# A change to a kernel

A Trainium2 kernel in raw Bass. Each change is traced through the code before it is run; then its result is given, and at the end why.

## The inputs

From the reference program:

~~~python
kernel_name = 'mk_gnn_preln_d2_gnn_r8_45eb65'
~~~

The reference program's inputs, by name, type and shape:

~~~text
x: float32 [12500, 64]
src: int32 [200000]
dst: int32 [200000]
edge_attr_64: float32 [200000, 64]
L0_gnn_W1l: float32 [64, 64]
L0_gnn_W1r: float32 [64, 64]
L0_gnn_b1: float32 [64]
L0_gnn_W2l: float32 [64, 64]
L0_gnn_W2r: float32 [64, 64]
L0_gnn_b2: float32 [64]
L1_gnn_W1: float32 [192, 64]
L1_gnn_b1: float32 [64]
L1_gnn_W2: float32 [64, 64]
L1_gnn_b2: float32 [64]
~~~

## The kernel

This version passes the check below. Parts that the changes do not touch are left out, as marked.

~~~python
from contextlib import ExitStack
import concourse.bass as bass
from concourse import mybir
P = 128
N = 12500
E = 200000
D = 64
D1 = D + 1
BT = 30
BE = BT * P
NB = -(-E // BE)
FULL = E // BE
REST = E - FULL * BE
W = P
W_SHIFT = 7
WINDOWS = N // W + 1
ROWS = WINDOWS * W
LAST = N - (WINDOWS - 1) * W
GW = 7
GROUPS = WINDOWS // GW
SW = 2 * W
SW_SHIFT = 8
SRC_WINDOWS = -(-N // SW)
GU = 7
NG = SRC_WINDOWS // GU
# ... lines 26 to 29 left out
FETCHED = 2
RB = 2
ET = 6
ES = BT // ET
SUB = ET * P
REST_P = REST // ET
REST_T = REST - REST_P * ET
LAG = 2
CH = 8
ZC = 1264
PT = 10
# ... lines 41 to 44 left out
PARTS = 3
# ... lines 46 to 54 left out
U32 = mybir.dt.uint32
# ... lines 56 to 58 left out
class Own:
    def __init__(self, nc, own, name):
        self.nc, self.own, self.name, self.all = nc, own, name, []
    def tmp(self, s, shape, dt=F32):
        return self.own.enter_context(self.nc.sbuf_tensor(f"{self.name}_{s}", shape, dt))
    def psum(self, s, shape, dt=F32):
        return self.own.enter_context(self.nc.psum_tensor(f"{self.name}_{s}", shape, dt))
    def sem(self, s):
        self.all.append(self.own.enter_context(self.nc.semaphore(f"{self.name}_{s}")))
        return self.all[-1]
    def clear(self):
        for sem in self.all:
            self.nc.gpsimd.sem_clear(sem)
    def sems(self, *names):
        return [self.sem(s) for s in names]
def several(n, make, s, *a):
    return [make(f"{s}{h}", *a) for h in range(n)]
def pair(make, s, *a):
    return several(2, make, s, *a)
def wait_alone(eng, sem, value):
    if not isinstance(value, int):
        value = eng.to_reg(value)
    eng.wait_ge(sem, 1)
    eng.wait_ge(sem, value)
def link(eng, ins, sem, value):
    ins.then_inc(sem, 1)
    eng.wait_ge(sem, value)
# ... lines 86 to 104 left out
def norm_vector(dve, k, s, part_ready, between=None):
    n = WINDOWS // s.parts
    for i in range(s.parts):
# ... lines 108 to 110 left out
        dve.scalar_tensor_tensor(k.centred[:, part, :], wide(s.sum[:, part], 2, [P, n, D]), -1.0 / D, k.x[:, part, :],
                                 ALU.mult, ALU.add).then_inc(s.centred, 1)
# ... lines 113 to 119 left out
    dve.tensor_scalar(s.var[:], s.var[:], 1.0 / D, EPS, ALU.mult, ALU.add).then_inc(s.var_ready, 1)
# ... lines 121 to 135 left out
class Norm:
    def __init__(self, k, o):
        self.parts = 7
        self.square = k.own
        self.sum, self.var, self.root, self.rough, self.fix = (o.tmp(t, [P, WINDOWS]) for t in ("sum", "var", "root", "rough", "fix"))
        self.step, self.centred, self.squared, self.var_ready, self.root_ready = o.sems("step", "centred", "squared", "var_ready", "root_ready")
def constants(nc, ctx, k):
    def sb(name, shape, dt=F32):
        return ctx.enter_context(nc.sbuf_tensor(name, shape, dt))
    def dram(name, shape, dt=F32):
        return nc.dram_tensor(name, shape, dt).ap()
    def sem(name):
        return ctx.enter_context(nc.semaphore(name))
    k.got_landed = several(NG, sem, "got_landed")
    k.missed_landed = {name: [sem(f"{name}_{what}_landed") for what in ("got", "other", "attr")] for name in ("missed1", "missed2", "missed3")}
# ... lines 151 to 153 left out
    k.iota = sb("iota", [P, SW])
    k.iota_b, k.nodes_b = sb("iota_b", [P, P], BF16), sb("nodes_b", [P, SW], BF16)
# ... lines 156 to 162 left out
    k.edge_attr_w = sb("edge_attr_w", [P, 2, D])
# ... lines 164 to 166 left out
    k.block_row = sb("block_row", [1, (1 + ES) * NB], I32)
    k.extra = sb("extra", [1, 1], I32)
    k.first_row = sb("first_row", [P, NG, FETCHED])
    k.place = sb("place", [P, NB, BT], U16)
    k.slot_src = sb("slot_src", [P, NB, SRC_WINDOWS], BF16)
    k.slot_dst = sb("slot_dst", [P, NB, SRC_WINDOWS], BF16)
    k.x = sb("x", [P, WINDOWS, D])
    k.rstd = sb("rstd", [P, WINDOWS])
    k.inv_count = sb("inv_count", [P, WINDOWS])
    k.acc = sb("acc", [P, WINDOWS + 2, D1])
# ... lines 177 to 183 stand in the diff
    k.sorted = dram("sorted_edges", [RB * RING_ROWS, D])
def setup(nc, k, io):
    with ExitStack() as own:
        o = Own(nc, own, "setup")
        norm_own = Own(nc, own, "norm0")
        norm = Norm(k, norm_own)
        spare = k.parts[0:NB].rearrange("q w i d -> q (w i d)").bitcast(F32)
        ids = [spare[:, 0:BE].bitcast(I32), k.acc[0:NB].rearrange("q w d -> q (w d)")[:, 0:BE].bitcast(I32)]
# ... lines 192 to 198 stand in the diff
        lowest, beyond = (o.tmp(s, [NB, ES], I32) for s in ("lowest", "beyond"))
        offset_i, reach_i = o.tmp("offset_i", [P, NB], I32), o.tmp("reach_i", [P, NB, ES], I32)
        reach = o.tmp("reach", [P, NB, ES])
        w_ps = o.psum("w_ps", [D, 8, D])
        ids_ps = pair(o.psum, "ids_ps", [P, AT, NB])
        tile_groups = [(t, min(t + AT, BT)) for t in range(0, BT, AT)]
        half = len(tile_groups)
        pieces = ((0,), (1, 2), (3, 4), (5, 6))
        x_landed = several(len(pieces), o.sem, "x_landed")
        ids_landed, ids_stored = ([o.sem(f"{s}_{what}") for s in ("src", "dst")] for what in ("landed", "stored"))
        cleared, ids_cleared, x_cleared, masks, w_landed, dst_float, src_float, relative, ids_turned, ids_kept = o.sems(
            "cleared", "ids_cleared", "x_cleared", "masks", "w_landed", "dst_float", "src_float", "relative", "ids_turned", "ids_kept")
        blocks_made, blocks_stored, offset_landed, row_landed, zeros_stored, w_turned, step, d_rows_made, d_rows_stored = o.sems(
# ... lines 212 to 216 left out
        def _(sp):
            most = NB // 16 * 16
            def load_ids(name, to, landed):
                for part in (slice(0, most), slice(most, FULL)):
                    sp.dma_start(to[part], io[name][part.start * BE:part.stop * BE].rearrange("(q e) -> q e", e=BE)).then_inc(landed, 16)
                sp.dma_start(to[FULL:NB, 0:REST], io[name][FULL * BE:E].rearrange("(q e) -> q e", q=1)).then_inc(landed, 16)
            def store(to, of, stored):
                for part in (slice(0, most), slice(most, FULL), slice(FULL, NB)):
                    sp.dma_start(to[part], of[part]).then_inc(stored, 16)
# ... lines 226 to 228 left out
            n = WINDOWS // norm.parts
# ... lines 230 to 239 left out
            for to, v in ((k.blocks[0], first), (k.blocks[1], offset), (k.pieces[0], lowest), (k.pieces[1], beyond)):
                sp.dma_start(to.rearrange("(q a) -> q a", q=NB), v[:]).then_inc(blocks_stored, 16)
            sp.wait_ge(blocks_stored, 16 * 4)
            sp.dma_start(offset_i[:], k.blocks[1:2, :].to_broadcast([P, NB])).then_inc(offset_landed, 16)
            sp.dma_start(reach_i[:].rearrange("p b j -> p (b j)"), k.pieces[1:2, :].to_broadcast([P, NB * ES])).then_inc(offset_landed, 16)
# ... lines 245 to 250 left out
            for stored in ids_stored:
                sp.wait_ge(stored, 16 * 3)
        @block.scalar
        def _(act):
            for i, name in enumerate(("L0_gnn_W1l", "L0_gnn_W1r", "L0_gnn_W2l", "L0_gnn_W2r")):
                act.dma_start(w_rows[:, i, :], io[name]).then_inc(w_landed, 16)
# ... lines 257 to 259 left out
            for to, name in ((k.conv_b[0], "L0_gnn_b1"), (k.conv_b[1], "L0_gnn_b2"), (k.edge_b1, "L1_gnn_b1")):
                act.dma_start(to[:], io[name].rearrange("(a d) -> a d", a=1).to_broadcast([P, D])).then_inc(w_landed, 16)
# ... lines 262 to 264 left out
            for i in range(2):
                act.dma_start(k.edge_attr_w[i * D:(i + 1) * D, i, :], w1[2 * D:3 * D, :]).then_inc(w_landed, 16)
            act.dma_start(windows_of_rows(k.b_table[ROWS:ROWS + SW, :]), zeros[:]).then_inc(zeros_stored, 16)
            def keep_ids(i):
                for g in range(i * half, (i + 1) * half):
                    t0, t1 = tile_groups[g % half]
                    to = (dst_f, src_i)[g // half]
# ... lines 272 to 300 left out
        def _(pe):
            pe.wait_ge(masks, 3)
            pe.wait_ge(w_landed, 16 * 13)
            for i in range(4):
                mm = pe.transpose(w_ps[:, i, :], w_rows[:, i, :], k.ident[0:D, 0:D])
            mm.then_inc(w_turned, 1)
            for g in range(2 * half):
# ... lines 308 to 314 left out
                for t in range(t0, t1):
                    mm = pe.transpose(ids_ps[g % 2][:, t - t0, :], ids_f[1 - g // half].rearrange("q (j p t) -> q j t p", j=ES, t=ET)[:, t // ET, t % ET, :],
                                      k.ident[0:NB, 0:NB])
                mm.then_inc(ids_turned, 1)
        @block.vector
        def _(dve):
            dve.memset(ids[1][32:NB, REST:], N).then_inc(ids_cleared, 1)
            dve.memset(ids[0][32:NB, REST:], NONE * SW).then_inc(ids_cleared, 1)
# ... lines 323 to 330 left out
            dve.sem_inc(cleared, 1)
# ... lines 332 to 334 left out
            link(dve, dve.tensor_reduce(lowest_f[:], dst.rearrange("q (j e) -> q j e", j=ES), AX, ALU.min), step, 2)
            link(dve, dve.tensor_reduce(least_f[:], lowest_f[:], AX, ALU.min), step, 3)
            dve.tensor_scalar(beyond_f[:], lowest_f[:], least_f[:, 0:1], None, ALU.subtract)
            dve.tensor_scalar(dst, dst, least_f[:, 0:1], 1.0, ALU.subtract, ALU.add).then_inc(relative, 1)
# ... lines 339 to 347 left out
            def keep_weights():
# ... lines 349 to 351 left out
                for to, mask in ((k.ident_b, k.ident), (k.before_b, ones)):
                    dve.tensor_copy(to[:], mask[:])
                dve.tensor_copy(k.iota_b[:], k.iota[:, 0:P])
                dve.tensor_scalar(k.nodes_b[:], k.iota[:], 1.0, None, ALU.add)
# ... lines 356 to 359 left out
            link(dve, dve.tensor_scalar(reach[:], reach_i[:], float(W), float(SW), ALU.add, ALU.min), step, 5)
            to = dst_f.rearrange("p b (j t) -> p (b j) t", j=ES)
            link(dve, dve.tensor_tensor(to, to, wide(reach[:].rearrange("p b j -> p (b j)"), 2, [P, NB * ES, ET]), ALU.is_gt), step, 6)
            dve.wait_ge(ids_kept, 2 * half)
            link(dve, dve.tensor_scalar(window_i[:], src_i[:], SW_SHIFT, None, ALU.arith_shift_right), step, 7)
            dve.scalar_tensor_tensor(k.src_window, dst_f, float(NONE), window_i[:], ALU.mult, ALU.add)
            link(dve, dve.tensor_scalar(src_i[:], src_i[:], SW - 1, None, ALU.bitwise_and), step, 8)
            dve.tensor_scalar(k.src_no, src_i[:], 1, None, ALU.add)
            dve.tensor_scalar(k.shift_to[:], offset_i[:], k.part_no[:, 0:1], None, ALU.add)
def project(nc, k, name, depth, weights, feed, relu, table, keep, steps=False, out=None, resident=False):
    with ExitStack() as own:
# ... lines 371 to 383 stand in the diff
            own.callback(o.clear)
# ... lines 385 to 391 stand in the diff
                    if n >= lag:
                        stage(g - lag, (h - lag) % 2, used + (h - lag) // 2, n if n == MANY else n - lag)
            in_rings(eng, GROUPS, 2, body, rounds=2)
            for late in range(1, 1 + max(lag for _, lag in stages)):
                for stage, lag in stages:
                    if lag >= late:
                        g = last + late - lag
                        stage(g, g % 2, g // 2, MANY)
        @block.vector
        def _(dve):
            def put(g, h, used, n):
                if n >= 2:
# ... lines 404 to 409 stand in the diff
                        dve.wait_ge(stored[h], 16 * used)
                    keep(dve, rows_ps[h][:, 0:GW, 0:cols], g, rows[h], step).then_inc(kept, 1)
                    return
                dve.wait_ge(first_ready, g + 1)
                dve.tensor_tensor(left[h][:], rows_ps[h][:, 0:GW, 0:D], rows_of(g, h)[:, :, 0, :], ALU.subtract)
                keep(dve, rows_ps[h][:, 0:GW, D:cols], g, None, step).then_inc(kept, 1)
            def third_part(g, h, used, n):
                dve.wait_ge(second_ready, g + 1)
                dve.tensor_tensor(rows_of(g, h)[:, :, 2, :], left[h][:], rows_of(g, h)[:, :, 1, :], ALU.subtract).then_inc(rows_ready, 1)
            if not split:
                staggered(dve, (put, 0), (take, 2))
            else:
                staggered(dve, (put, 0), (third_part, 3), (take, 2))
        @block.tensor
        def _(pe):
            def turn(g, h, used, n):
                wait_alone(pe, staged, g + 1)
                if n >= 2:
                    wait_alone(pe, h_t_ready, g - 1)
                for i in range(GW):
                    mm = pe.transpose(turn_ps[h][0:depth, i, :], stage[h][:, i, :], k.ident[:])
                mm.then_inc(turned, 1)
            def products(g, h, used, n):
                pe.wait_ge(h_t_ready, g + 1)
                if n >= 2:
                    pe.wait_ge(kept, g - 1)
                for i in range(GW):
                    mm = pe.matmul(rows_ps[h][:, i, 0:cols], h_t[h][:, i, :], weights[:], start=True, stop=True)
                mm.then_inc(product, 1)
            staggered(pe, (turn, 1), (products, 2))
        @block.scalar
        def _(act):
            def turn_back(g, h, used, n):
                act.wait_ge(turned, g + 1)
# ... lines 444 to 458 stand in the diff
        if stored is None:
            return
        @block.sync
# ... lines 462 to 473 stand in the diff
                for h in range(2):
                    body(2 * i + h, h, i, MANY)
            for g in (last - 1, last):
                body(g, g % 2, g // 2, MANY)
            for h in range(2):
                sp.wait_ge(stored[h], 16 * (GROUPS // 2) + (16 if out is not None and h == last % 2 else 0))
class Sorting:
    def __init__(self, k, o):
        self.k = k
        self.member, self.planes = o.tmp("member", [P, BT, SRC_COLS], BF16), o.tmp("planes", [P, BT, 2, SRC_COLS], BF16)
        self.number = pair(o.tmp, "number", [P, 3, BT, QUAD], BF16)
        self.earlier, self.tile_rows = o.tmp("earlier", [BT, SRC_WINDOWS], BF16), o.tmp("tile_rows", [BT, BT, P], BF16)
# ... lines 486 to 490 left out
        self.row = o.tmp("slot_row", [SRC_WINDOWS, P], BF16)
        self.count_ps, self.rank_ps, self.slot_ps = o.psum("count_ps", [P, 512]), o.psum("rank_ps", [P, 512]), o.psum("slot_ps", [P, 512])
        self.row_ps = o.psum("row_ps", [P, 1024], BF16)
        self.numbered, self.member_made, self.planes_made, self.counted, self.earlier_kept, self.ranked, self.ranks_kept, self.chosen_made = o.sems(
            "numbered", "member_made", "planes_made", "counted", "earlier_kept", "ranked", "ranks_kept", "chosen_made")
        self.rank_taken, self.rank_kept, self.rank_spread, self.hot_made, self.scattered, self.slots_taken, self.row_turned, self.row_made = o.sems(
            "rank_taken", "rank_kept", "rank_spread", "slot_hot_made", "scattered", "slots_taken", "row_turned", "row_made")
        self.tables_made, self.row_stored, self.missed_summed, self.step = o.sems("tables_made", "row_stored", "missed_summed", "sort_step")
    def spread_numbers(self, act, c, h, n):
        if n >= 2:
            wait_alone(act, self.planes_made, c - 1)
        act.copy(self.number[h][:].rearrange("p i t q -> p (i t) q"),
                 wide(self.k.numbers[:, bass.ds(c, 1)].rearrange("p c i t -> p (c i t)"), 2, [P, 3 * BT, QUAD])).then_inc(self.numbered, 1)
# ... lines 504 to 518 left out
    def count(self, pe, c, n):
# ... lines 520 to 522 left out
        for t in range(BT):
            mm = pe.matmul(self.count_ps[0:BT, 0:SRC_WINDOWS], self.k.later_tile[:, BT - 1 - t:2 * BT - 1 - t], self.member[:, t, 0:SRC_WINDOWS],
                           start=(t == 0), stop=(t == BT - 1))
        mm.then_inc(self.counted, 1)
    def keep_earlier(self, act, c, n):
# ... lines 528 to 530 left out
        act.copy(self.earlier[:], self.count_ps[0:BT, 0:SRC_WINDOWS]).then_inc(self.earlier_kept, 1)
    def prefix(self, pe, c, n, j):
# ... lines 533 to 539 left out
        to = self.rank_ps[:, 0:PT * SRC_WINDOWS].rearrange("p (t w) -> p t w", w=SRC_WINDOWS)
        pe.matmul(to, self.k.before_b[:], self.member[:, j * PT:(j + 1) * PT, 0:SRC_WINDOWS], start=True, stop=False, skip_group_check=True)
        for t in tiles:
            mm = pe.matmul(to[:, t - j * PT, :], self.tile_rows[:, t, :], self.earlier[:], start=False, stop=(t == tiles[-1]), skip_group_check=True)
        mm.then_inc(self.ranked, 1)
    def keep_ranks(self, act, c, n, j):
# ... lines 546 to 548 left out
        act.copy(self.ranks[:, j * PT:(j + 1) * PT, :].rearrange("p t w -> p (t w)"), self.rank_ps[:, 0:PT * SRC_WINDOWS]).then_inc(self.ranks_kept, 1)
# ... lines 550 to 552 left out
    def sum_chosen(self, dve, c, n):
# ... lines 554 to 556 left out
        dve.tensor_reduce(self.rank[:], self.ranks[:], AX, ALU.add).then_inc(self.rank_taken, 1)
    def keep_rank(self, act, c):
        wait_alone(act, self.rank_taken, c + 1)
        act.copy(self.rank_of[:, bass.ds(c, 1), :].rearrange("p c t -> p (c t)"), self.rank[:]).then_inc(self.rank_kept, 1)
# ... lines 561 to 571 left out
    def scatter(self, pe, c, n, j):
# ... lines 573 to 577 left out
        to = self.slot_ps[:, 0:2 * SRC_WINDOWS].rearrange("p (i w) -> p i w", i=2)
        for t in range(j * PT, (j + 1) * PT):
            mm = pe.matmul(to, self.hot[:, t, :], self.planes[:, t, :, 0:SRC_WINDOWS], start=(t == 0), stop=(t == BT - 1))
        if j == PIECES - 1:
            mm.then_inc(self.scattered, 1)
# ... lines 583 to 626 left out
def conv(nc, k, name, sorting):
    with ExitStack() as own:
        o = Own(nc, own, name)
        cols = D1 if sorting else D
# ... lines 631 to 638 left out
        rows = several(bufs, o.tmp, "rows", [P, 2, PARTS * D + 2], BF16)
# ... lines 640 to 644 left out
        rows_ps, sums = several(banks, o.psum, "rows_ps", [P, 512]), pair(o.psum, "sums", [P, 512])
        got, index = [o.tmp(f"got{g}", [P, n, PARTS * D + 2], BF16) for g, n in enumerate(fetched)], pair(o.tmp, "index", [P, NG, FETCHED], U32)
# ... lines 647 to 682 left out
        def _(sp):
# ... lines 684 to 693 left out
            if not sorting:
                sp.wait_ge(zero_made, 1)
                to = k.sorted.rearrange("(p r) d -> p (r d)", p=P)
# ... lines 697 to 738 left out
        def _(pe):
            def expand(b, h, n, i):
# ... lines 741 to 745 left out
                for u in range(u0, u1):
                    at = (u - u0) * PARTS * D
                    for v in range(2):
                        mm = pe.matmul(rows_ps[(bs * h + i) % banks][:, at:at + PARTS * D], hot_t[(h + g) % 2][:, v, u * P:(u + 1) * P],
                                       k.parts[:, 2 * (GU * g + u) + v].rearrange("p i d -> p (i d)"), start=(v == 0), stop=(v == 1))
                mm.then_inc(expanded, 1)
            def reduce(b, h, n, i):
# ... lines 753 to 761 left out
                for u, row in here:
                    for v in range(2):
                        mm = pe.matmul(sums[h][:, v * wide_cols:(v + 1) * wide_cols], hot_d[(h + g) % 2][:, u, v * P:(v + 1) * P], row,
# ... lines 765 to 767 left out
            def move(b, n):
# ... lines 769 to 771 left out
                to = [moved_ps[:, v * cols:(v + 2) * cols] for v in range(2)]
# ... lines 773 to 819 left out
        def _(act):
# ... lines 821 to 825 left out
            def take_dst(b, h, n):
# ... lines 827 to 831 left out
                if not sorting:
# ... lines 833 to 836 left out
                    act.copy(index[h][:], row_of[:, bass.ds(b, 1)].rearrange("p b g f -> p (b g) f")).then_inc(index_made, 1)
# ... lines 838 to 868 left out
        def _(dve):
# ... lines 870 to 872 left out
            def make_hot(b, h, n, g):
# ... lines 874 to 885 left out
                same_number(dve, hot_d[hot], k.nodes_b[:] if sorting else nodes_ps[:, 0:SW // 2].bitcast(BF16), dst_of[h], g).then_inc(hot_d_made, 1)
            def take(b, h, n):
# ... lines 888 to 892 left out
                dve.tensor_reduce(block_sum[:, :, 0:D], both[:, :, 0:PARTS * D].rearrange("p v (i d) -> p v d i", i=PARTS), AX, ALU.add).then_inc(summed, 1)
            def add(b, n):
# ... lines 895 to 899 left out
                dve.tensor_tensor(part, part, moved_ps[:, 0:3 * cols].rearrange("p (v d) -> p v d", v=3), ALU.add).then_inc(added, 1)
# ... lines 901 to 912 left out
            def second(b, h, n):
                m = n if n == MANY else n + 2
                for g in range(3, NG):
# ... lines 916 to 919 left out
                    if g == 4 and n >= 1:
                        add(b - 1, n if n == MANY else n - 1)
# ... lines 922 to 934 left out
            if not sorting:
                link(dve, dve.tensor_copy(nodes_ps[:, 0:SW // 2], k.nodes_b[:].bitcast(F32)), nodes_kept, 1)
                units = k.slot_src[:].rearrange("p b (g u) -> p b g u", u=GU)[:, :, :, GU - FETCHED:GU]
                dve.tensor_tensor(row_of[:], units, wide(k.first_row[:], 1, [P, NB, NG, FETCHED]), ALU.add).then_inc(rows_numbered, 1)
                make_hot(0, 0, 0, 0)
            in_turn(dve, first, second)
            take(NB - 1, (NB - 1) % 2, MANY)
            add(NB - 1, MANY)
            if sorting:
                s.count_missed(dve)
def sum_edges(nc, k, edge_attr):
    with ExitStack() as own:
# ... lines 947 to 954 stand in the diff
        totals = pair(o.tmp, "totals", [P, GU, D1])
        src_of = pair(o.tmp, "src_of", [P, SRC_WINDOWS, QUAD], BF16)
        attr_ps, rows_ps, nodes_ps = o.psum("attr_ps", [P, 4, P]), pair(o.psum, "rows_ps", [P, CH, D]), o.psum("nodes_ps", [P, 512])
        a_ps, sums = pair(o.psum, "a_ps", [P, CH, D]), pair(o.psum, "sums", [P, 512])
        attr_landed, dst_landed, b_landed, scattered = (several(ES, o.sem, s) for s in ("attr_landed", "dst_landed", "b_landed", "scattered"))
        edges_landed, row_landed = several(NG, o.sem, "edges_landed"), several(NG, o.sem, "row_landed")
        turned, attr_ready, hot_b_made, product, rows_ready, index_made = o.sems("turned", "attr_ready", "hot_b_made", "product", "rows_ready", "index_made")
        split, a_first, a_second, src_ready, rest_landed, nodes_kept = o.sems("split", "a_first", "a_second", "src_ready", "rest_landed", "nodes_kept")
        hot_t_made, expanded, totaled, totals_kept, hot_made, summed, added = o.sems(
# ... lines 964 to 966 left out
        def in_turn(eng, slot, step=None, blocks=2):
            def first(b, h, n):
                if step is not None:
# ... lines 970 to 995 left out
        def one_on(b, h, j):
            to = (b, h, j + 1) if j + 1 < ES else (b + 1, 1 - h, 0)
            return to if placed(to[0], to[2]) else None
        @block.sync
        def _(sp):
            last = edge_attr[FULL * BE:FULL * BE + REST_P * ET, :].rearrange("(p t) d -> p (t d)", t=ET)
            rest = edge_attr[FULL * BE + REST_P * ET:E, :].rearrange("(p t) d -> p (t d)", p=1)
            most = REST_P // 16 * 16
            def load(b, h, n, j):
                if n >= 1:
                    sp.wait_ge(turned, ES * (b - 1) + j + 1)
                if isinstance(b, int) and b == NB - 1:
                    sp.dma_start(attr[j][REST_P:REST_P + 1, 0:REST_T * D], rest).then_inc(rest_landed, 16)
                    sp.dma_start(attr[j][most:REST_P, :], last[most:REST_P, :]).then_inc(rest_landed, 16)
                    sp.wait_ge(rest_landed, 32)
                    sp.dma_start(attr[j][0:most, :], last[0:most, :]).then_inc(attr_landed[j], 16)
                else:
                    sp.dma_start(attr[j][:], edge_attr[0:FULL * BE, :].rearrange("(p t) d -> p (t d)", t=ET)[bass.ds((ES * b + j) * P, P), :]).then_inc(attr_landed[j], 16)
                if n >= 1:
                    sp.wait_ge(product, ES * (b - 1) + j + 1)
                least = sp.value_load(k.block_row[0:1, bass.ds(ES * b + (NB + j), 1)], min_val=0, max_val=N)
                sp.dma_start(b_win[j][:], k.b_table[bass.ds(least, P), :]).then_inc(b_landed[j], 16)
                if n >= 1:
                    sp.wait_ge(hot_b_made, ES * (b - 1) + j + 1)
                sp.dma_start(dst_row[j][:], k.dst_rows[bass.ds(b, 1), j * ET * P:(j + 1) * ET * P].to_broadcast([P, ET * P])).then_inc(dst_landed[j], 16)
            def take(b, h, n, j):
                at = b - LAG
                if j == 0:
                    for s in range(ES):
                        sp.wait_ge(scattered[s], 16 * ET * (at + (1 if placed(at, s) else 0)))
                sp.wait_ge(hot_t_made, NG * at + j + 1)
                sp.dma_start(slot_row[j][:], k.slot_rows[bass.ds(at, 1), j * GU * P:(j + 1) * GU * P].to_broadcast([P, GU * P])).then_inc(row_landed[j], 16)
                sp.wait_ge(totaled, NG * at + j + 1)
                sp.dma_start(edges[j][:], k.sorted[h * RING_ROWS:h * RING_ROWS + SLOTS, :].rearrange("(i w) d -> i w d", w=SRC_WINDOWS)[:, j * GU:(j + 1) * GU, :]).then_inc(edges_landed[j], 16)
            def slot(b, h, n, j):
                if j < ES and placed(b, j):
# ... lines 1032 to 1036 left out
        def _(pool):
            def slot(b, h, n, j):
                if j >= ES or not placed(b, j):
# ... lines 1040 to 1045 left out
                wait_alone(pool, rows_ready, ES * b + j + 1)
                used = REST_P + 1 if isinstance(b, int) and b == NB - 1 else P
                for t in range(ET):
                    at = j * ET + t
                    pool.indirect_dma_start(k.sorted, bass.IndirectOffsetOnAxis(ap=index[h][0:used, at:at + 1], axis=0), rows[j][0:used, t, :], None).then_inc(scattered[j], 16)
            in_turn(pool, slot)
            for s in range(ES):
                pool.wait_ge(scattered[s], 16 * ET * (NB if placed(NB - 1, s) else NB - 1))
        @block.tensor
        def _(pe):
            pe.sem_inc(expanded, 2)
            pe.sem_inc(summed, 4)
            def turn(b, h, n, j):
                q = ES * b + j
                pe.wait_ge(attr_landed[j], 16 * (b + 1))
                if n >= 1 or j >= 1:
                    pe.wait_ge(attr_ready, q)
                for i in range(ET // 2):
                    mm = pe.transpose(attr_ps[:, i, :], attr[j][:, i * P:(i + 1) * P], k.ident[:])
                mm.then_inc(turned, 1)
            def products(b, h, n, j):
                q = ES * b + j
                to = (h + j) % 2
# ... lines 1069 to 1082 stand in the diff
                pe.wait_ge(hot_t_made, number + 1 + NG)
                pe.wait_ge(totals_kept, number - 1 + NG + 1)
                for u in range(GU):
                    for v in range(2):
                        for i in range(PARTS):
                            mm = pe.matmul(a_ps[at][:, u, :], hot_t[at][:, v, u * P:(u + 1) * P], k.parts[:, 2 * (GU * j + u) + v, i, :],
                                           start=(v == 0 and i == 0), stop=(v == 1 and i == PARTS - 1))
                mm.then_inc(expanded, 1)
            def sum_up(b, g, at):
# ... lines 1092 to 1094 left out
                for w in range(2 * GU):
# ... lines 1096 to 1098 left out
                    to = sums[half][:, (w % GU) * D1:(w % GU + 1) * D1]
                    mm = pe.matmul(to, hot[at][:, u, v * P:(v + 1) * P], totals[at][:, u, :], start=True, stop=True, skip_group_check=True)
                    if w % GU == GU - 1:
                        mm.then_inc(summed, 1)
            def slot(b, h, n, j):
                if j < ES and placed(b, j):
                    if n == 0 and j == 0:
                        turn(0, 0, 0, 0)
                    if one_on(b, h, j) is not None:
# ... lines 1108 to 1119 left out
        def _(act):
            def turned_back(b, h, n, j):
                q = ES * b + j
                act.wait_ge(turned, q + 1)
                if n >= 1 or j >= 2:
                    act.wait_ge(product, q - 1)
                act.copy(attr_t[(h + j) % 2][:], attr_ps[:, 0:ET // 2, :]).then_inc(attr_ready, 1)
            def rest(b, h, n, j):
                q = ES * b + j
                act.wait_ge(product, q + 1)
                if n >= 1:
                    act.wait_ge(scattered[j], 16 * ET * b)
                act.copy(rows[j][:], rows_ps[(h + j) % 2][:, 0:ET, :]).then_inc(rows_ready, 1)
# ... lines 1133 to 1137 left out
            def split_first(i):
                part = slice(i * GW, (i + 1) * GW)
                act.copy(k.parts[:, part, 0, :], own_a[:, part, :]).then_inc(a_first, 1)
            def split_second(i):
                part = slice(i * GW, (i + 1) * GW)
                act.wait_ge(split, 2 * i + 1)
                act.copy(k.parts[:, part, 1, :], left[i % 2][:]).then_inc(a_second, 1)
            def step(b, h, n):
                at = b - LAG
                if n >= LAG and after(b, n, 0, 0)[0]:
                    wait_alone(act, hot_made, NG * at + 1)
                    act.copy(src_of[h][:], wide(k.slot_src[:, bass.ds(at, 1), :].rearrange("p b w -> p (b w)"), 2, [P, SRC_WINDOWS, QUAD])).then_inc(src_ready, 1)
# ... lines 1150 to 1169 left out
        def _(dve):
# ... lines 1171 to 1173 left out
            dve.sem_inc(totaled, NG)
            dve.sem_inc(hot_t_made, NG)
            dve.sem_inc(totals_kept, NG + 1)
            dve.sem_inc(hot_made, NG + 1)
            dve.sem_inc(added, 2)
            def make_hot_b(b, h, n, j):
                q = ES * b + j
                dve.wait_ge(dst_landed[j], 16 * (b + 1))
                if n >= 1 or j >= 2:
                    dve.wait_ge(product, q - 1)
                dve.tensor_scalar(hot_b[(h + j) % 2][:], dst_row[j][:], k.node_of[:, 0:1], None, ALU.is_equal).then_inc(hot_b_made, 1)
            def make_index(b, h, n):
                if n >= 2:
                    for s in range(ES):
                        dve.wait_ge(scattered[s], 16 * ET * (b - 1))
                dve.tensor_scalar(index[h][:], k.place[:, bass.ds(b, 1), :].rearrange("p b t -> p (b t)"), float(h * RING_ROWS), None, ALU.add).then_inc(index_made, 1)
            def split_rest(i):
                part = slice(i * GW, (i + 1) * GW)
                dve.wait_ge(a_first, i + 1)
                dve.tensor_tensor(left[i % 2][:], own_a[:, part, :], k.parts[:, part, 0, :], ALU.subtract).then_inc(split, 1)
                dve.wait_ge(a_second, i + 1)
                dve.tensor_tensor(k.parts[:, part, 2, :], left[i % 2][:], k.parts[:, part, 1, :], ALU.subtract).then_inc(split, 1)
# ... lines 1196 to 1202 left out
            def add_edges(b, g, at):
# ... lines 1204 to 1206 left out
                dve.tensor_tensor(a_ps[at][:, 0:GU, :], a_ps[at][:, 0:GU, :], edges[g][:], ALU.add).then_inc(totaled, 1)
            def make_hot(b, h, g, at):
# ... lines 1209 to 1212 left out
                same_number(dve, hot[at], nodes_ps[:, 0:SW // 2].bitcast(BF16), src_of[h], g).then_inc(hot_made, 1)
            def add_sums(b, g):
                number = NG * b + g
                for half in range(2):
# ... lines 1217 to 1219 left out
                    dve.tensor_tensor(part, part, sums[half][:, 0:GU * D1].rearrange("p (w d) -> p w d", d=D1), ALU.add).then_inc(added, 1)
# ... lines 1221 to 1223 left out
            def slot(b, h, n, j):
# ... lines 1225 to 1230 left out
                if j < ES and placed(b, j) and one_on(b, h, j) is not None:
# ... lines 1232 to 1243 left out
                if n == 1 and j == NG - 1:
                    dve.wait_ge(split, 2 * GROUPS)
# ... lines 1246 to 1251 left out
            for g in (NG - 2, NG - 1):
                add_sums(NB - 1, g)
def add_missed(nc, k, name, io, table, cols, edges):
    with ExitStack() as own:
        o = Own(nc, own, name)
        half, per_bank = SRC_WINDOWS, GU
        src_i, dst_i, key = (o.tmp(s, [P, BT], I32) for s in ("src_i", "dst_i", "key"))
# ... lines 1259 to 1265 stand in the diff
        attr_ps = o.psum("attr_ps", [P, 512])
        table_stored, tables_made, ids_landed, ids_taken, index_made = o.sems("table_stored", "tables_made", "ids_landed", "ids_taken", "index_made")
        got_landed, other_landed, attr_landed = k.missed_landed[name]
        rows_taken = o.sem("rows_taken")
        turned, attr_ready, attr_product, spread_made, product, cleared, added, counted, step = o.sems(
            "turned", "attr_ready", "attr_product", "spread_made", "product", "cleared", "added", "counted", "step")
        per_tile = 10
# ... lines 1273 to 1277 left out
        def _(sp):
            with missing(sp):
                sp.dma_start(windows_of_rows(table), k.parts[:].rearrange("p w i d -> p w (i d)")).then_inc(table_stored, 16)
                sp.wait_ge(table_stored, 16)
                with sp.Fori(0, 2) as part:
                    with sp.Fori(0, NB) as b:
                        sp.wait_ge(ids_taken, part * NB + b + 1)
                        for i, to in enumerate((src_i, dst_i)):
                            sp.dma_start(to[:].rearrange("p (j t) -> p j t", j=ES), k.ids[i, bass.ds(b, 1), :].rearrange("a (j p t) -> (a p) j t", j=ES, t=ET)).then_inc(ids_landed, 16)
        @block.gpsimd
        def _(pool):
            with missing(pool):
                pool.iota(edge_no[:], [[SUB, ES], [1, ET]], base=0, channel_multiplier=ET, allow_small_or_imprecise_dtypes=True)
                pool.iota(block_start[:], [[BE, NB]], base=0, channel_multiplier=0, allow_small_or_imprecise_dtypes=True).then_inc(tables_made, 1)
                pool.wait_ge(table_stored, 16)
                with pool.Fori(0, 2) as part:
                    with pool.Fori(0, NB) as b:
                        number = part * NB + b
                        wait_alone(pool, index_made, number + 1)
                        for t in range(BT):
# ... lines 1298 to 1304 stand in the diff
            with missing(pe):
                with pe.Fori(0, 2) as part:
                    wait_alone(pe, cleared, part + 1)
                    with pe.Fori(0, NB) as b:
                        for t in range(BT):
                            tile = (part * NB + b) * BT + t
                            if edges:
                                pe.wait_ge(attr_landed, tile * 16 + 16)
                                pe.transpose(attr_ps[:, 0:P], attr[:], k.ident[:]).then_inc(turned, 1)
                                pe.wait_ge(attr_ready, tile + 1)
                                pe.matmul(attr_ps[:, P:P + D], attr_t[:], k.edge_attr_w[0:D, 0, :], start=True, stop=True).then_inc(attr_product, 1)
                            pe.wait_ge(spread_made, tile + 1)
                            for i, bank in enumerate(banks):
                                mm = pe.matmul(bank[:, 0:per_bank * cols], hot_node[:], spread[:, i * per_bank:(i + 1) * per_bank, :].rearrange("p w d -> p (w d)"),
                                               start=False, stop=False, skip_group_check=True)
                            mm.then_inc(product, 1)
        @block.vector
        def _(dve):
            with missing(dve):
                dve.memset(row[:], 1.0)
                dve.memset(attr[:], 0.0)
                dve.wait_ge(tables_made, 1)
                dve.sem_inc(ids_taken, 1)
                dve.sem_inc(rows_taken, 1)
                with dve.Fori(0, 2) as part:
# ... lines 1330 to 1332 left out
                    with dve.Fori(0, NB) as b:
# ... lines 1334 to 1336 left out
                        dve.tensor_scalar(row_no[:], src_i[:], ROWS - 1, None, ALU.min)
                        dve.tensor_scalar(other_no[:], dst_i[:], ROWS - 1, None, ALU.min)
                        dve.tensor_scalar(attr_no[:], edge_no[:], block_start[:, bass.ds(b, 1)], float(E - 1), ALU.add, ALU.min).then_inc(index_made, 1)
                        link(dve, dve.tensor_scalar(real[:], src_i[:], N, None, ALU.is_lt), step, done + 1)
                        link(dve, dve.scalar_tensor_tensor(missed[:], k.place[:, bass.ds(b, 1), :].rearrange("p b t -> p (b t)"), float(SLOTS), real[:], ALU.is_ge, ALU.mult), step, done + 2)
                        of = src_i if edges else dst_i
                        link(dve, dve.tensor_scalar(key[:], of[:], W_SHIFT, None, ALU.arith_shift_right), step, done + 3)
                        link(dve, dve.tensor_copy(key_window[:], key[:]), step, done + 4)
                        link(dve, dve.tensor_scalar(key[:], of[:], W - 1, None, ALU.bitwise_and), step, done + 5)
                        link(dve, dve.tensor_copy(key_node[:], key[:]), step, done + 6)
                        dve.sem_inc(ids_taken, 1)
                        for t in range(BT):
                            tile, at = number * BT + t, done + 6 + per_tile * t
                            dve.wait_ge(got_landed, tile * 16 + 16)
                            link(dve, dve.tensor_tensor(rest[:], got[:, 1, :], got[:, 2, :], ALU.add), step, at + 1)
# ... lines 1352 to 1360 stand in the diff
                                dve.wait_ge(attr_product, tile + 1)
                                link(dve, dve.tensor_tensor(row[:, 0:D], row[:, 0:D], attr_ps[:, P:P + D], ALU.add), step, at + 7)
                                link(dve, dve.tensor_scalar(row[:, 0:D], row[:, 0:D], 0.0, None, ALU.max), step, at + 8)
                            else:
                                dve.sem_inc(step, 6)
                            dve.sem_inc(rows_taken, 1)
                            dve.tensor_scalar(hot_node[:], k.iota[:, 0:P], key_node[:, t:t + 1], missed[:, t:t + 1], ALU.is_equal, ALU.mult)
                            link(dve, dve.tensor_scalar(hot_window[:], k.iota[:, bass.ds(part * half, half)], key_window[:, t:t + 1], None, ALU.is_equal), step, at + 9)
                            dve.tensor_tensor(spread[:], wide(row[:, 0:cols], 1, [P, half, cols]), wide(hot_window[:], 2, [P, half, cols]), ALU.mult).then_inc(spread_made, 1)
                            dve.wait_ge(product, tile + 1)
                            dve.sem_inc(step, 1)
                    for i, bank in enumerate(banks):
                        to = k.acc[:, bass.ds(part * half + i * per_bank, per_bank), 0:cols]
                        last = dve.tensor_tensor(to, to, bank[:, 0:per_bank * cols].rearrange("p (w d) -> p w d", d=cols), ALU.add)
                    link(dve, last, added, part + 1)
            if cols == D1:
                link(dve, dve.tensor_scalar(k.inv_count[:], k.acc[:, 0:WINDOWS, D], 1.0, None, ALU.max), counted, 1)
                dve.reciprocal(k.inv_count[:], k.inv_count[:])
def second_norm(nc, k, acc):
    with ExitStack() as own:
        o = Own(nc, own, "norm1")
        norm, mean_ready, x_ready = Norm(k, o), o.sem("mean_ready"), o.sem("x_ready")
        block = own.enter_context(nc.Block())
        @block.vector
        def _(dve):
            def part_ready(i, part):
                dve.wait_ge(mean_ready, i + 1)
                link(dve, dve.tensor_tensor(k.x[:, part, :], k.x[:, part, :], norm.square[:, part, :], ALU.add), x_ready, i + 1)
            norm_vector(dve, k, norm, part_ready)
        @block.gpsimd
        def _(pool):
            n = WINDOWS // norm.parts
            for i in range(norm.parts):
# ... lines 1394 to 1398 left out
def group(g):
    return bass.ds(g * GW, GW)
def program(nc, io, out):
    k = Core()
    shape = [P, GW, D]
    with ExitStack() as ctx:
# ... lines 1405 to 1408 left out
        def keep_own(bias):
            def keep(dve, part, g, rows, step):
                return dve.tensor_tensor(k.own[:, group(g), :], part, wide(bias[:], 1, shape), ALU.add)
# ... lines 1412 to 1458 left out
~~~

## The check

Each version is built for the chip and then run in the instruction-level simulator with its race detector on. The run must end, and the outputs must be finite and agree with the reference within bounds. A version can fail by a data race, a semaphore race, a deadlock, NaN or inf, wrong values, a read of memory that it has not written, or a refusal by the build. The simulator fills memory that was never written with NaN and refuses most reads of bytes that still belong to an earlier tile.

## Change 1, to the kernel above

~~~diff
--- before.py
+++ after.py
@@ -177,7 +177,7 @@
     k.parts = sb("parts", [P, WINDOWS, PARTS, D], BF16)
     k.parts_table = dram("parts_table", [ROWS, PARTS * D], BF16)
     k.ids = dram("ids", [2, NB, BE], I32)
-    k.b_table = dram("b_table", [ROWS + SW, PARTS * D], BF16)
+    k.b_table = dram("b_table", [ROWS + SW, D])
     k.slot_rows = dram("slot_rows", [NB, SLOTS], BF16)
     k.dst_rows = dram("dst_rows", [NB, BE], BF16)
     k.blocks, k.pieces = dram("blocks", [2, NB], I32), dram("pieces", [2, NB * ES], I32)
@@ -192,7 +192,7 @@
         ids_f = [k.acc[0:NB].rearrange("q w d -> q (w d)")[:, 0:BE], spare[:, BE:2 * BE]]
         d_rows = o.tmp("d_rows", [NB, BT, P], BF16)
         dst_f, src_i, window_i = o.tmp("dst_f", [P, NB, BT])[:], o.tmp("src_i", [P, NB, BT], I32), o.tmp("window_i", [P, NB, BT], I32)
-        zeros, w_rows = o.tmp("zeros", [P, 2, PARTS * D], BF16), o.tmp("w_rows", [D, 4, D])
+        zeros, w_rows = o.tmp("zeros", [P, 2, D]), o.tmp("w_rows", [D, 4, D])
         ones = o.tmp("ones", [P, P])
         least_f, lowest_f, beyond_f = o.tmp("least_f", [NB, 1]), o.tmp("lowest_f", [NB, ES]), o.tmp("beyond_f", [NB, ES])
         least, first, offset = (o.tmp(s, [NB, 1], I32) for s in ("least", "first", "offset"))
@@ -371,13 +371,13 @@
         o = Own(nc, own, name)
         cols = weights.shape[-1]
         stage, h_t = pair(o.tmp, "stage", [P, GW, depth]), pair(o.tmp, "h_t", [depth, GW, P])
-        split = resident or table is not None
+        split, halves = resident, table is not None and not resident
         if not resident:
-            rows = pair(o.tmp, "rows", [P, GW, PARTS, D], BF16) if split else pair(o.tmp, "rows", [P, GW, D])
+            rows = pair(o.tmp, "rows", [P, GW, D])
         left = pair(o.tmp, "left", [P, GW, D]) if split else (None, None)
         turn_ps, rows_ps = pair(o.psum, "turn_ps", [P, GW + 1, P]), pair(o.psum, "rows_ps", [P, GW + 1, P])
         staged, turned, h_t_ready, product, kept = o.sems("staged", "turned", "h_t_ready", "product", "kept")
-        first_ready, second_ready, rows_ready = o.sems("first_ready", "second_ready", "rows_ready") if split else (None, None, None)
+        first_ready, second_ready, rows_ready = o.sems("first_ready", "second_ready", "rows_ready") if split else (None, None, o.sem("rows_ready"))
         step = o.sem("step") if steps else None
         stored = pair(o.sem, "stored") if table is not None or not resident else None
         if resident:
@@ -385,7 +385,7 @@
         block = own.enter_context(nc.Block())
         last = GROUPS - 1
         def rows_of(g, h):
-            return k.parts[:, group(g)] if resident else rows[h][:]
+            return k.parts[:, group(g)]
         def staggered(eng, *stages):
             def body(g, h, used, n):
                 for stage, lag in stages:
@@ -404,6 +404,10 @@
                     dve.wait_ge(turned, g - 1)
                 feed(dve, stage[h], g, step).then_inc(staged, 1)
             def take(g, h, used, n):
+                if halves:
+                    dve.wait_ge(rows_ready, g + 1)
+                    keep(dve, rows_ps[h][:, 0:GW, D:cols], g, None, step).then_inc(kept, 1)
+                    return
                 if not split:
                     dve.wait_ge(product, g + 1)
                     if n >= 2:
@@ -444,15 +448,20 @@
                 if n >= 2:
                     act.wait_ge(product, g - 1)
                 act.activation(h_t[h][:], turn_ps[h][0:depth, 0:GW, :], ACT.Relu if relu else ACT.Copy).then_inc(h_t_ready, 1)
+            def keep_rows(g, h, used, n):
+                act.wait_ge(product, g + 1)
+                if n >= 2:
+                    act.wait_ge(stored[h], 16 * used)
+                act.copy(rows[h][:], rows_ps[h][:, 0:GW, 0:D]).then_inc(rows_ready, 1)
             def first_part(g, h, used, n):
                 act.wait_ge(product, g + 1)
-                if n >= 2 and not resident:
-                    act.wait_ge(stored[h], 16 * used)
                 act.copy(rows_of(g, h)[:, :, 0, :], rows_ps[h][:, 0:GW, 0:D]).then_inc(first_ready, 1)
             def second_part(g, h, used, n):
                 act.wait_ge(kept, g + 1)
                 act.copy(rows_of(g, h)[:, :, 1, :], left[h][:]).then_inc(second_ready, 1)
-            if not split:
+            if halves:
+                staggered(act, (turn_back, 1), (keep_rows, 2))
+            elif not split:
                 staggered(act, (turn_back, 1))
             else:
                 staggered(act, (turn_back, 1), (second_part, 3), (first_part, 2))
@@ -462,12 +471,12 @@
         def _(sp):
             to = windows_of_rows(out[0:(WINDOWS - 1) * W, :] if out is not None else table[0:ROWS, :])
             def body(g, h, used, n):
-                sp.wait_ge(rows_ready if split else kept, g + 1)
+                sp.wait_ge(rows_ready if table is not None else kept, g + 1)
                 if out is not None and isinstance(g, int) and g == last:
                     sp.dma_start(to[:, g * GW:WINDOWS - 1, :], rows[h][:, 0:GW - 1, :]).then_inc(stored[h], 16)
                     sp.dma_start(out[(WINDOWS - 1) * W:N, :], rows[h][0:LAST, GW - 1, :]).then_inc(stored[h], 16)
                 else:
-                    sp.dma_start(to[:, bass.ds(g * GW, GW), :], rows_of(g, h).rearrange("p w i d -> p w (i d)") if split else rows[h][:]).then_inc(stored[h], 16)
+                    sp.dma_start(to[:, bass.ds(g * GW, GW), :], rows_of(g, h).rearrange("p w i d -> p w (i d)") if resident else rows[h][:]).then_inc(stored[h], 16)
             for g in range(2):
                 body(g, g, 0, g)
             with sp.Fori(1, GROUPS // 2 - 1) as i:
@@ -947,8 +956,8 @@
         o = Own(nc, own, "edge")
         acc, sub = k.acc, ET * D
         attr, dst_row, rows = (several(ES, o.tmp, s, shape, dt) for s, shape, dt in (("attr", [P, sub], F32), ("dst_row", [P, ET * P], BF16), ("rows", [P, ET, D], F32)))
-        attr_t, hot_b = pair(o.tmp, "attr_t", [P, ET // 2, P]), pair(o.tmp, "hot_b", [P, ET * P], BF16)
-        b_win, index = several(ES, o.tmp, "b_win", [P, PARTS * D], BF16), pair(o.tmp, "index", [P, BT], U32)
+        attr_t, hot_b = pair(o.tmp, "attr_t", [P, ET // 2, P]), pair(o.tmp, "hot_b", [P, ET * P])
+        b_win, index = several(ES, o.tmp, "b_win", [P, D]), pair(o.tmp, "index", [P, BT], U32)
         edges, slot_row = several(NG, o.tmp, "edges", [P, GU, D]), several(NG, o.tmp, "slot_row", [P, GU * P], BF16)
         hot_t, hot = pair(o.tmp, "hot_t", [P, 2, GU * P], BF16), pair(o.tmp, "hot", [P, GU, SW])
         left = pair(o.tmp, "left", [P, GW, D])
@@ -1069,14 +1078,12 @@
                 pe.wait_ge(attr_ready, q + 1)
                 if n >= 1 or j >= 2:
                     pe.wait_ge(rows_ready, q - 1)
-                for t in range(ET):
-                    pe.matmul(rows_ps[to][:, t, :], attr_t[to][:, t // 2, :], k.edge_attr_w[:, t % 2, :], start=(t == 0), stop=False, skip_group_check=True)
+                for i in range(ET // 2):
+                    pe.matmul(rows_ps[to][:, 2 * i:2 * i + 2, :], attr_t[to][:, i, :], k.edge_attr_w[:], start=(i == 0), stop=False, skip_group_check=True)
                 pe.wait_ge(hot_b_made, q + 1)
                 pe.wait_ge(b_landed[j], 16 * (b + 1))
                 for t in range(ET):
-                    for i in range(PARTS):
-                        mm = pe.matmul(rows_ps[to][:, t, :], hot_b[to][:, t * P:(t + 1) * P], b_win[j][:, i * D:(i + 1) * D],
-                                       start=False, stop=(t == ET - 1 and i == PARTS - 1), skip_group_check=True)
+                    mm = pe.matmul(rows_ps[to][:, t, :], hot_b[to][:, t * P:(t + 1) * P], b_win[j][:], start=False, stop=(t == ET - 1), skip_group_check=True)
                 mm.then_inc(product, 1)
             def expand(b, h, j):
                 number, at = NG * (b - LAG) + j, (h + j) % 2
@@ -1259,7 +1266,7 @@
         row_no, other_no, attr_no = (o.tmp(s, [P, BT], U32) for s in ("row_no", "other_no", "attr_no"))
         real, missed, key_window, key_node = (o.tmp(s, [P, BT]) for s in ("real", "missed", "key_window", "key_node"))
         edge_no, block_start = o.tmp("edge_no", [P, BT]), o.tmp("block_start", [P, NB])
-        got, other, attr = o.tmp("got", [P, PARTS, D], BF16), o.tmp("other", [P, PARTS, D], BF16), o.tmp("attr", [P, P])
+        got, other, attr = o.tmp("got", [P, PARTS, D], BF16), o.tmp("other", [P, D]), o.tmp("attr", [P, P])
         attr_t, rest, row = o.tmp("attr_t", [D, P]), o.tmp("rest", [P, D]), o.tmp("row", [P, D1])
         hot_node, hot_window, spread = o.tmp("hot_node", [P, P]), o.tmp("hot_window", [P, half]), o.tmp("spread", [P, half, cols])
         banks = several(half // per_bank, o.psum, "bank", [P, 512])
@@ -1298,7 +1305,7 @@
                             wait_alone(pool, rows_taken, number * BT + t + 1)
                             pool.indirect_dma_start(got[:].rearrange("p i d -> p (i d)"), None, table, bass.IndirectOffsetOnAxis(ap=row_no[:, t:t + 1], axis=0)).then_inc(got_landed, 16)
                             if edges:
-                                pool.indirect_dma_start(other[:].rearrange("p i d -> p (i d)"), None, k.b_table, bass.IndirectOffsetOnAxis(ap=other_no[:, t:t + 1], axis=0)).then_inc(other_landed, 16)
+                                pool.indirect_dma_start(other[:], None, k.b_table, bass.IndirectOffsetOnAxis(ap=other_no[:, t:t + 1], axis=0)).then_inc(other_landed, 16)
                                 pool.indirect_dma_start(attr[:, 0:D], None, io["edge_attr_64"], bass.IndirectOffsetOnAxis(ap=attr_no[:, t:t + 1], axis=0)).then_inc(attr_landed, 16)
         @block.tensor
         def _(pe):
@@ -1352,9 +1359,8 @@
                             link(dve, dve.tensor_tensor(row[:, 0:D], rest[:], got[:, 0, :], ALU.add), step, at + 2)
                             if edges:
                                 dve.wait_ge(other_landed, tile * 16 + 16)
-                                link(dve, dve.tensor_tensor(rest[:], other[:, 1, :], other[:, 2, :], ALU.add), step, at + 3)
-                                link(dve, dve.tensor_tensor(rest[:], rest[:], other[:, 0, :], ALU.add), step, at + 4)
-                                link(dve, dve.tensor_tensor(row[:, 0:D], row[:, 0:D], rest[:], ALU.add), step, at + 5)
+                                dve.sem_inc(step, 2)
+                                link(dve, dve.tensor_tensor(row[:, 0:D], row[:, 0:D], other[:], ALU.add), step, at + 5)
                                 dve.wait_ge(turned, tile + 1)
                                 link(dve, dve.tensor_copy(attr_t[:], attr_ps[0:D, 0:P]), step, at + 6)
                                 dve.sem_inc(attr_ready, 1)
~~~

### Trace

1. The hunks, in order.
   - `k.b_table` goes from `[12800, 192]` BF16 to `[12800, 64]` fp32.
   - Setup's `zeros` goes from `[P, 2, 192]` BF16 to `[P, 2, 64]` fp32.
   - `project`: `split = resident`, new `halves`; `rows` is always fp32 `[P, GW, D]`; `rows_ready` exists on every path.
   - `rows_of` always returns a `k.parts` slice.
   - `take` gains a `halves` branch that waits on `rows_ready`.
   - Act gains `keep_rows`; `first_part` loses its `stored` wait.
   - The SP store picks `rows_ready` or `kept` by `table`, and its source by `resident`.
   - `sum_edges`: `hot_b` and `b_win` become fp32.
   - `products`: three attribute matmuls of 128 columns replace six of 64; one window matmul per tile replaces three.
   - `add_missed`: `other` is `[P, D]` fp32, its gather is unsplit, and two links become `dve.sem_inc(step, 2)`.

2. Table shapes. `ROWS` = 98*128 = 12544, `SW` = 256, so the table has 12800 rows. `zeros` fills rows 12544 to 12799 with 2*64 fp32 per partition, matching `windows_of_rows(k.b_table[ROWS:ROWS + SW, :])`. The store of `rows[h][:]`, `[P, 7, 64]` fp32, matches the destination, so no DMA casts. `least` is at most 12500, and 12500+128 = 12628 stays inside. The memset of `zeros` is in the omitted setup lines; its name is unchanged.

3. Which `project` paths exist? Resident: `split` true, `halves` false, names as before. Table and not resident: `halves` true. Output only: both false, `take` uses `kept`, and SP waits on `kept` because `table` is None. Does anything on the halves path touch `first_ready`, `left` or `second_ready`, now None? `take` returns before those lines, `third_part` is not scheduled, and `first_part`/`second_part` are only defined. SP's `rows_of` call is guarded by `if resident`. No None is used.

4. Removed wait: `act.wait_ge(stored[h], 16 * used)` in `first_part` was under `not resident`. That case no longer reaches `first_part`. `keep_rows` carries the same wait: g=0,1 none; g=2 waits `stored[0]` >= 16; g=3 `stored[1]` >= 16; g=13 `stored[1]` >= 96, after stores 1,3,...,11, six of them. The count agrees. Each parity has one outstanding store when this wait is made, because the next store into that slot needs the new `rows_ready`.

5. PSUM ordering in halves. `rows_ps[h]` is `[P, 8, 128]` fp32, 4 KiB, two banks. Act copies columns 0:64 and increments `rows_ready`; DVE waits `rows_ready` >= g+1 and then reads columns 64:128. Could both read one bank at once, which the Trainium skill's PSUM page makes a collision? The DVE wait separates them. PE overwrites the slot at g+2 after `kept` >= g+1, which follows DVE, which follows Act. Both reads are covered transitively.

6. Does the new chain cycle? Iteration m: PE does turn(m-1), products(m-2); Act does turn_back(m-1), keep_rows(m-2); DVE does put(m), take(m-2). products(m-2) needs `kept` >= m-3, from take(m-4) in DVE iteration m-2, which needs keep_rows(m-4) in Act iteration m-2. That needs products(m-4). turn_back(m-1) needs products(m-3), in PE iteration m-1. put(m) needs turn(m-2), in PE iteration m-1. Everything points backwards. At m=2: turn(1), products(0) need `staged` 2 and `h_t_ready` 1; put(0), put(1) and turn_back(0) supply them. The tail uses `late` 1 and 2: at g=last=13, turn_back(13) runs first, then keep_rows(12), then keep_rows(13). DVE takes 12 and 13. SP waits 14 last. It drains.

7. Semaphores: `rows_ready` is incremented only by Act in halves and waited monotonically by SP and DVE. It is in `o.all`, which the callback clears after the block only if `resident`.

8. Attribute matmul. `k.edge_attr_w` is `[P, 2, D]`, with rows 0..63 loaded in plane 0 and rows 64..127 in plane 1. The earlier code multiplied all 128 rows by plane `t % 2`, so the other halves already had to be zero. The merged matmul gives tile 2i in columns 0..63 and tile 2i+1 in 64..127, i.e. `rows_ps[to][:, 2 * i:2 * i + 2, :]`. `rows_ps` is 8*64*4 = 2048 bytes, one bank, and N=128 fits. i=0 has `start=True`, clearing the bank's bits; i=1,2 meet clear bits and overwrite, including the previous trip's stale sums. All six tiles then have set bits before the window matmuls accumulate onto them. Values are right.

9. Window matmul. `hot_b` fp32 `[P, 768]` against `b_win` fp32 `[P, 64]`: matching types, both SBUF, output fp32 PSUM. `tensor_scalar` from BF16 `dst_row` to fp32 `hot_b` is an ordinary DVE conversion of 0/1. Does a multi-term sum go missing? The three BF16 terms were one fp32 value; a single fp32 product replaces them. The final matmul, t=5, carries `product`. The attribute product already uses fp32 operands.

10. Reuse: `hot_b` waits `product` >= q-1, so q=2 waits for product 1, i.e. q=0, in the same parity. `b_win[j]` reload waits `product` >= ES*(b-1)+j+1. For b=1, j=4 that is 5, the fifth product. The readers did not move past these.

11. `add_missed` step counts: link at+2 completes `row`; `sem_inc(step, 2)` takes the count to at+4; the `row += other` link reaches at+5 and waits for it. The next link is at+6. The non-edge branch adds 6 from at+2 to at+8, in agreement. `row`'s read is after the at+2 wait. `other` is read after `other_landed` >= 16*(tile+1), and `rows_taken` is raised only after at+5, so the next gather cannot overwrite it early. `other_no` is capped at 12543, inside the table, and the rows are 64 wide as `other` is. `rest` still serves `got`.

12. Space. In `sum_edges`, `hot_b` grows from 2*1536 to 2*3072 bytes, +3072; `b_win` shrinks from 5*384 to 5*256, -640. Net +2432 bytes. `project` shrinks on the table path (rows 2*2688 to 2*1792, and `left` gone). The sum of the edge phase cannot be formed, because several constant allocations are in omitted lines. This remains an open risk for a build refusal.

13. Weighing: no printed wait, count or shape fails. The riskiest new access is Act's `keep_rows` read of `rows_ps` beside DVE's `keep`, closed by `dve.wait_ge(rows_ready, g + 1)`. The remaining doubt is the 2432 bytes in the edge phase. The forecast is a pass.

Verdict before the run: it passes the check (chance of passing: 84 in 100).

### Result

The version passed the check. It also gave the right result on a Trainium2 chip.

## Why change 1 passed

A near version failed with a data race:

~~~text
PsumBankConflict: PSUM bank conflict (core 0): Activation READ(edge_in_rows_ps0) and the earlier DVE READ(edge_in_rows_ps0) both use PSUM bank 4, partitions 0-31, and nothing orders them: the earlier instruction is DVE instruction #3334 and engine Activation is only synchronized with DVE instructions through #3332.
Prior Instruction I-12152 : DVE TensorTensor wait:S[edge_in_product]>=1 out=[dt.float32@acc_set:[[6500, 128], [1, 448]]] in=[dt.float32@edge_in_rows_ps0_set+64:[[1024, 128], [128, 7], [1, 64]], dt.float32@edge_b1_set:[[64, 128], [0, 7], [1, 64]]] op=AluOpType.add  update:S[edge_in_kept]++1
[cut]
~~~

From that version to this one:

~~~diff
--- before.py
+++ after.py
@@ -406,5 +406,5 @@
             def take(g, h, used, n):
                 if halves:
-                    dve.wait_ge(product, g + 1)
+                    dve.wait_ge(rows_ready, g + 1)
                     keep(dve, rows_ps[h][:, 0:GW, D:cols], g, None, step).then_inc(kept, 1)
                     return
@@ -438,6 +438,4 @@
                 if n >= 2:
                     pe.wait_ge(kept, g - 1)
-                    if halves:
-                        pe.wait_ge(rows_ready, g - 1)
                 for i in range(GW):
                     mm = pe.matmul(rows_ps[h][:, i, 0:cols], h_t[h][:, i, :], weights[:], start=True, stop=True)
~~~

The change could most easily have broken where two engines drain one product. In `project` with `halves`, Act copies `rows_ps[h][:, 0:GW, 0:D]` and DVE keeps `rows_ps[h][:, 0:GW, D:cols]`. Each of the 7 windows has both column halves in one 128-column slot, so every bank of `rows_ps[h]` is read by both engines.

The deciding rule comes from the message and the Trainium skill's PSUM page. Two engines reading one bank and quadrant at once collide, even on disjoint columns and even when both only read.

The line that holds it is `dve.wait_ge(rows_ready, g + 1)`. Act raises `rows_ready` on completion of its copy, so DVE reads afterwards. `kept` then follows both reads, so the wait `pe.wait_ge(kept, g - 1)` protects both before PE overwrites the slot.

The near version had `dve.wait_ge(product, g + 1)`. `product` released both engines together: I-12152 waits `S[edge_in_product]>=1` and reads `edge_in_rows_ps0` from offset 64, while an Activation read of the same tensor in bank 4 was synchronized only through DVE #3332, not #3334. Chaining DVE behind Act removes that pair. The kernel before the change ordered the two reads too: Act's `first_part` raised `first_ready`, and DVE waited for it before touching the bank.

The trace in hindsight. The forecast was right. Step 5 decided it: it asked whether Act and DVE could read one bank together and closed that with the `rows_ready` wait, the exact pair the near version's message shows. Step 6 supports it by showing that the new Act-to-DVE link closes no cycle. Step 2 left the memset of `zeros` to omitted lines, and step 8 inferred the zero halves of `k.edge_attr_w`, whose clearing is not printed. Step 12 left open whether the net 2432 bytes fit; the build accepted the version, which settles that doubt. The pass also agrees with the merged attribute matmul and the step counts in `add_missed`, as far as the test's inputs exercise them.

To carry over. When a PSUM result is split so that ScalarE and VectorE each read part of it, check that one engine's wait is on the other's completion, not on the shared matmul semaphore: disjoint columns of one bank still collide, read against read included.
